# A change to a kernel

A Trainium2 kernel in Tile for eight cores. Each change is traced through the code before it is run; then its result is given, and at the end why.

## The inputs

From the reference program:

~~~python
kernel_name = 'mk_conv_preact_d1_conv_nchw128_1e71f8'
~~~

The reference program's inputs, by name, type and shape, before any split over the cores:

~~~text
x: bfloat16 [1, 128, 224, 224]
L0_conv_b_rel_table: bfloat16 [169, 4]
L0_conv_b_qkv_w: bfloat16 [384, 128]
L0_conv_b_proj_w: bfloat16 [128, 128]
L0_conv_b_proj_b: bfloat16 [128]
L0_conv_b_ln_g: bfloat16 [128]
L0_conv_b_ln_b: bfloat16 [128]
L0_conv_b_fc1_w: bfloat16 [512, 128]
L0_conv_b_fc1_b: bfloat16 [512]
L0_conv_b_fc2_w: bfloat16 [128, 512]
L0_conv_b_fc2_b: bfloat16 [128]
L0_conv_g_rel_table: bfloat16 [3969, 4]
L0_conv_g_qkv_w: bfloat16 [384, 128]
L0_conv_g_proj_w: bfloat16 [128, 128]
L0_conv_g_proj_b: bfloat16 [128]
L0_conv_g_ln_g: bfloat16 [128]
L0_conv_g_ln_b: bfloat16 [128]
L0_conv_g_fc1_w: bfloat16 [512, 128]
L0_conv_g_fc1_b: bfloat16 [512]
L0_conv_g_fc2_w: bfloat16 [128, 512]
L0_conv_g_fc2_b: bfloat16 [128]
~~~

## The kernel

This version passes the check below. Parts that the changes do not touch are left out, as marked.

~~~python
import numpy as np
import concourse.bass as bass
from concourse import mybir
BF = mybir.dt.bfloat16
F32 = mybir.dt.float32
AF = mybir.ActivationFunctionType
OP = mybir.AluOpType
ET = mybir.EngineType
ALL = [list(range(8))]
SQ = float(np.sqrt(32.0))
NF = 6272
SH = 25.0
LIM = 60.0
def input_shard_spec():
    return {}
def kernel(tc, ins, outs):
    nc = tc.nc
    act, vec, pool, pe, sp = nc.scalar, nc.vector, nc.gpsimd, nc.tensor, nc.sync
    pid = nc.partition_id()
    act.preload_act_table_set("natural_log_exp_and_others")
    W = {k[8:]: v for k, v in ins.items() if k != "x"}
    xf = ins["x"][:, :, :, :].rearrange("o c h w -> (o c) (h w)")
    xu = xf.rearrange("p (c u) -> p c u", u=392)
    of = outs[0][:, :, :, :].rearrange("o c h w -> (o c) (h w)")
# ... lines 25 to 39 left out
    cdat = np.concatenate([eye, eye - 1.0 / 128, np.tile(np.eye(32)[::-1], (4, 1)), np.ones((128, 32)),
# ... lines 41 to 43 left out
    Ts = nc.dram_tensor("Ts", [4 * 63 * 63], BF)
    G2 = [nc.dram_tensor(f"G2_{a}", [8, 128, 980], BF) for a in range(3)]
    KV = [nc.dram_tensor(f"KV_{a}", [8, 128, 3328], BF) for a in range(3)]
    R2 = [nc.dram_tensor(f"R2_{a}", [8, 128, 896], BF) for a in range(2)]
    R1 = nc.dram_tensor("R1", [8, 128, 128 * 28], BF)
    open_pools = []
    def enter(cm):
        open_pools.append(cm)
        return cm.__enter__()
    cst = enter(tc.tile_pool(name="cst", bufs=1))
    S_pool = enter(tc.tile_pool(name="S", bufs=2, space=bass.MemoryType.PSUM))
    A_pool = enter(tc.tile_pool(name="A", bufs=2, space=bass.MemoryType.PSUM))
    M_pool = enter(tc.tile_pool(name="M", bufs=2, space=bass.MemoryType.PSUM))
    def mt():
        return M_pool.tile([128, 512], F32, name="mt")
    def at():
        return A_pool.tile([128, 512], F32, name="at")
    def st():
        return S_pool.tile([128, 2, 512], F32, name="st")
    cb = cst.tile([128, 1042], BF, name="cb")
    gr = cst.tile([128, 128], F32, name="gr")
# ... lines 65 to 69 left out
    ytp = enter(tc.tile_pool(name="ytp", bufs=1))
    wplc = tc.tile_pool(name="wpl", bufs=1)
# ... lines 72 to 74 left out
    eps5 = cst.tile([128, 1], F32, name="eps5")
    vec.memset(eps5[:], 1e-5)
    def load_w(pf, wp):
        wn = wp.tile([128, 3, 128], BF, name="wn" + pf)
        act.dma_start(out=wn[:], in_=W[pf + "_qkv_w"][:, :].rearrange("(j o) i -> o j i", j=3))
        pw = wp.tile([128, 128], BF, name="pw" + pf)
        act.dma_start(out=pw[:], in_=W[pf + "_proj_w"][:, :])
        f1 = wp.tile([128, 4, 128], BF, name="f1" + pf)
        act.dma_start(out=f1[:], in_=W[pf + "_fc1_w"][:, :].rearrange("(j e) i -> e j i", j=4))
        f2 = wp.tile([128, 512], BF, name="f2" + pf)
        act.dma_start(out=f2[:], in_=W[pf + "_fc2_w"][:, :])
        v = wp.tile([128, 4], BF, name="v" + pf)
        for i, n in enumerate(["_proj_b", "_ln_g", "_ln_b", "_fc2_b"]):
            act.dma_start(out=v[:, i:i + 1], in_=W[pf + n][:].rearrange("(p o) -> p o", o=1))
        b1 = wp.tile([128, 4], BF, name="b1" + pf)
        act.dma_start(out=b1[:], in_=W[pf + "_fc1_b"][:].rearrange("(j p) -> p j", j=4))
        return wn, pw, f1, f2, v, b1
    def prep(pf, wp, wn, pw, f1, f2, v, b1):
        r = {}
        ps = mt()
# ... lines 95 to 97 left out
        w4 = cst.tile([128, 4, 128], BF, name="w4" + pf)
        vec.tensor_copy(w4[:], ps[:].rearrange("p (j f) -> p j f", j=4))
        r["q"], r["k"], r["v"], r["p"] = (w4[:, j, :] for j in range(4))
        ps = mt()
        for j in range(4):
            pe.matmul(ps[:, j * 128:(j + 1) * 128], f2[:, j * 128:(j + 1) * 128], ident, start=True, stop=True)
        w2t = wp.tile([128, 4, 128], BF, name="w2t" + pf)
        vec.tensor_copy(w2t[:], ps[:].rearrange("p (j f) -> p j f", j=4))
        ps = mt()
# ... lines 107 to 110 left out
        cbv = cst.tile([128, 1], F32, name="cbv" + pf)
        vec.tensor_copy(cbv[:], ps[:, 128:129])
        r["cb"] = cbv
        nhl = wp.tile([128, 2, 128], BF, name="nhl" + pf)
        mhl = cst.tile([128, 2, 128], BF, name="mhl" + pf)
        tf = wp.tile([128, 2, 128], F32, name="tf" + pf)
        vec.tensor_copy(tf[:, 0, :], ps[:, 0:128])
        gf = wp.tile([128, 4], F32, name="gf" + pf)
        vec.tensor_copy(gf[:], v[:])
        vec.tensor_scalar(out=tf[:, 1, :], in0=tf[:, 0, :], scalar1=gf[:, 1:2], scalar2=None, op0=OP.mult)
# ... lines 121 to 124 left out
        bc = wp.tile([128, 6, 128], BF, name="bc" + pf)
        on = wp.tile([128, 128], BF, name="on" + pf)
        vec.memset(on[:], 1.0)
        b1f = wp.tile([128, 4], F32, name="b1f" + pf)
# ... lines 129 to 137 left out
        cr = cst.tile([128, 128], F32, name="cr" + pf)
# ... lines 139 to 141 left out
    gs = cst.tile([128, 6], F32, name="gs")
# ... lines 143 to 146 left out
    one32 = cst.tile([128, 1], F32, name="one32")
    tiny = cst.tile([128, 1], F32, name="tiny")
    flg = cst.tile([128, 48], F32, name="flg")
    nbm = cst.tile([128, 1], F32, name="nbm")
    bex = cst.tile([128, 2], F32, name="bex")
    EB = [cst.tile([128, 4, 44, 32], BF, name="E1"), cst.tile([128, 4, 32, 32], BF, name="E2")]
    tn = wpl.tile([63, 63, 4], BF, name="tn")
    tt = wpl.tile([63, 4, 63], BF, name="tt")
    def load_weights():
        act.dma_start(out=tn[:], in_=W["g_rel_table"][:, :].rearrange("(u v) h -> u v h", u=63))
        pool.tensor_copy(tt[:], tn[:].rearrange("u v h -> u h v"))
        act.dma_start(out=Ts[:].rearrange("(h u v) -> u h v", h=4, u=63), in_=tt[:])
        for pf in "gb":
            raww[pf] = load_w(pf, wpl)
    def setup_weights(s1r):
        wb.update(prep("b", wpl, *raww["b"]))
        wg.update(prep("g", wpl, *raww["g"]))
        for nm in "qk":
            t = cst.tile([128, 2, 128], BF, name="wa" + nm)
# ... lines 166 to 172 left out
        bm = wpl.tile([63, 2], F32, name="bm")
        vec.tensor_reduce(out=bm[:, 0:1], in_=tt[:].rearrange("u h v -> u (h v)"), op=OP.max, axis=mybir.AxisListType.X)
        vec.tensor_reduce(out=bm[:, 1:2], in_=tt[:].rearrange("u h v -> u (h v)"), op=OP.min, axis=mybir.AxisListType.X)
        bmb = wpl.tile([63, 2, 128], BF, name="bmb")
# ... lines 177 to 183 left out
        vec.tensor_scalar(out=nbm[:], in0=bex[:, 0:1], scalar1=-1.0, scalar2=None, op0=OP.mult)
        for h in range(4):
            raw = s1r.tile([128, 60, 32], BF, name="ebraw", bufs=2)
            for r2 in range(4):
                sp.dma_start(out=raw[32 * r2:32 * r2 + 32, :, :], in_=bass.AP(Ts[:].tensor, h * 3969 + (3 - r2) * 63, [[1, 32], [63, 60], [1, 32]]))
            e = s1r.tile([128, 1920], BF, name="ebf", bufs=2)
# ... lines 190 to 197 left out
    def stage1(exact):
        y1c = tc.tile_pool(name="y1p", bufs=1)
        y1p = y1c.__enter__()
        Y1 = y1p.tile([128, 128, 49], BF, name="Y1")
        s1c = tc.tile_pool(name="s1", bufs=1)
        s1 = s1c.__enter__()
        s1rc = tc.tile_pool(name="s1r", bufs=3)
        s1r = s1rc.__enter__()
        xo = s1.tile([128, NF], BF, name="xo")
        for p in range(4):
            sp.dma_start(out=xo[:, p * 1568:(p + 1) * 1568], in_=xf[:, bass.ds(pid * NF + p * 1568, 1568)])
        if not exact:
            load_weights()
            stt = s1.tile([128, 16, vec.BN_STATS_DIM], F32, name="stt")
            for i in range(16):
                vec.bn_stats(stt[:, i, :], xo[:, i * 392:(i + 1) * 392])
            mv = s1.tile([128, 2], F32, name="mv")
            vec.bn_aggr(mv[:], stt[:])
            mine = s1.tile([128, 2], F32, name="mine")
            vec.tensor_copy(mine[:, 0:1], mv[:, 0:1])
            vec.scalar_tensor_tensor(out=mine[:, 1:2], in0=mv[:, 0:1], scalar=mv[:, 0:1], in1=mv[:, 1:2], op0=OP.mult, op1=OP.add)
            every = s1.tile([128, 8, 2], F32, name="every")
            with tc.collective(replica_groups=ALL, shared_outs=[every[:]], sems=1) as cc:
                (rs,) = cc.sems
                cc.remote_dma_broadcast_einops(every[:], mine[:], remote_sem=rs, repeat="R p f -> S p R f")
                cc.wait_inc(rs, 16, acquire=[every[:]])
            setup_weights(s1r)
            ps = mt()
# ... lines 226 to 232 left out
        xn = s1.tile([128, NF + 512], BF, name="xn")
# ... lines 234 to 241 left out
        qT = s1.tile([128, NF + 512], BF, name="qT")
        pool.memset(qT[:, NF:], 0.0)
        kT = s1.tile([128, NF + 512], BF, name="kT")
        pool.memset(kT[:, NF:], 0.0)
        V1 = s1.tile([128, 64, 128], BF, name="V1")
        O1 = s1.tile([128, NF], BF, name="O1")
        chunks = [(i * 512, min(512, NF - i * 512)) for i in range(13)]
        def qk(c):
            c0, n = chunks[c]
            ps = mt()
            pe.matmul(ps[:, :n], wb["q"], xn[:, c0:c0 + n], start=True, stop=True)
            vec.tensor_scalar(out=qT[:, c0:c0 + n], in0=ps[:, :n], scalar1=SQ, scalar2=None, op0=OP.mult)
            ps = mt()
            pe.matmul(ps[:, :n], wb["k"], xn[:, c0:c0 + n], start=True, stop=True)
            act.copy(kT[:, c0:c0 + n], ps[:, :n])
            yield
        def vg(g):
# ... lines 259 to 267 left out
            if g % 2:
                act.copy(dst, src)
            else:
                vec.tensor_copy(dst, src)
            yield
        def tail(c):
            c0, n = chunks[c]
            nj = n // 128
            ps = mt()
            pe.matmul(ps[:, :n], wb["p"], O1[:, c0:c0 + n], start=True, stop=False)
            pe.matmul(ps[:, :n], cmat, xn[:, c0:c0 + n], start=False, stop=True)
            yc = s1r.tile([128, 512], BF, name="yc")
            act.activation(yc[:, :n], ps[:, :n], AF.Identity, bias=wb["cb"][:])
            sq = s1r.tile([128, 512], BF, name="sq")
            vec.tensor_mul(sq[:, :n], yc[:, :n], yc[:, :n])
            yield
            pv = mt()
            for j in range(nj):
                pe.matmul(pv[:, j:j + 1], sq[:, j * 128:(j + 1) * 128], inv, start=True, stop=True)
            rs = s1r.tile([128, 8], F32, name="rs")
            act.activation(rs[:, 0:nj], pv[:, 0:nj], AF.Ln, bias=eps5[:])
            act.activation(rs[:, 4:4 + nj], rs[:, 0:nj], AF.Exp, scale=-0.5)
            yield
            pz = mt()
            for j in range(nj):
                for t in range(2):
                    pe.matmul(pz[:, j * 128:(j + 1) * 128], yc[:, j * 128:(j + 1) * 128], wb["m"][:, t, :], start=(t == 0), stop=(t == 1))
            for j in range(nj):
                vec.scalar_tensor_tensor(out=Y1[:, :, c0 // 128 + j], in0=pz[:, j * 128:(j + 1) * 128], scalar=rs[:, 4 + j:5 + j], in1=wb["c"][:], op0=OP.mult, op1=OP.add)
            yield
        braw = s1.tile([128, 49, 4], BF, name="braw")
        vec.memset(braw[:], 0.0)
        for w in range(2):
            for i1 in range(7):
                src = bass.AP(tb, i1 * 52, [[52, 7], [4, 7], [1, 28]])
                sp.dma_start(out=braw[64 * w:64 * w + 49, 7 * i1:7 * i1 + 7, :].rearrange("p a h -> p (a h)"), in_=src)
        if exact:
            B1 = s1.tile([128, 4, 8, 49], BF, name="B1")
            B1t = s1.tile([128, 4, 8, 49], BF, name="B1t")
            for i in range(8):
                pool.tensor_copy(B1[:, :, i, :], braw[:].rearrange("p q h -> p h q"))
                pool.tensor_copy(B1t[:, :, i, :], braw[:, ::-1, :].rearrange("p q h -> p h q"))
            for f, n in ((qk, 13), (vg, 16)):
                for c in range(n):
                    for _ in f(c):
                        pass
            for p in range(4):
                for hr in range(2):
# ... lines 316 to 318 left out
                    for hp in range(2):
                        S = st()
# ... lines 321 to 329 left out
                        mx = s1r.tile([128, 16], BF, name="mx1")
                        vec.tensor_reduce(out=mx[:].rearrange("p (a i) -> p a i", a=2), in_=S[:, :, 0:392].rearrange("p a (i t) -> p a i t", t=49), op=OP.max, axis=mybir.AxisListType.X)
                        d = s1r.tile([128, 16, 49], BF, name="dm1")
                        vec.tensor_tensor(out=d[:], in0=mx[:].unsqueeze(2).to_broadcast([128, 16, 49]), in1=dl49.unsqueeze(1).to_broadcast([128, 16, 49]), op=OP.mult)
                        dm.append(d)
                    for hp in range(2):
                        S = st()
# ... lines 337 to 347 left out
                        P = s1r.tile([128, 2, 392], BF, name="P1")
# ... lines 349 to 360 left out
                    for w in range(2):
                        lr = s1r.tile([128, 392], F32, name="lr")
                        act.activation(lr[:], sm[w][:, 0:392], AF.Ln)
                        rr = s1r.tile([128, 392], F32, name="rr")
# ... lines 365 to 371 left out
        else:
            bt = s1.tile([128, 676], BF, name="bt")
            sp.dma_start(out=bt[:], in_=bass.AP(tb, 0, [[0, 128], [1, 676]]))
            bx = s1.tile([128, 2], F32, name="bx")
# ... lines 376 to 378 left out
            nb1 = s1.tile([128, 1], F32, name="nb1")
# ... lines 380 to 382 left out
            Eb = s1.tile([128, 4, 8, 49], BF, name="Eb")
            es = s1.tile([128, 196], BF, name="es")
# ... lines 385 to 387 left out
            acc = s1.tile([128, 392], F32, name="acc")
            pool.memset(acc[:], 0.0)
            Pst = {}
            def sc(n):
                p, hr, hp = n // 4, n // 2 % 2, n % 2
                S = st()
# ... lines 394 to 402 left out
                P = s1r.tile([128, 2, 392], BF, name="P1", bufs=5)
# ... lines 404 to 406 left out
            def avn(n):
                p, q4 = n // 4, n % 4
                Ps = [Pst[n // 2 * 2], Pst[n // 2 * 2 + 1]]
                X = [at(), at()]
                for i in range(4):
                    for w in range(2):
                        for h in range(4):
                            o = (n % 2 * 4 + i) * 49
                            pe.matmul(X[w][32 * h:32 * h + 32, i * 49:(i + 1) * 49], V1[64 * w:64 * w + 49, p * 16 + q4 * 4 + i, 32 * h:32 * h + 32],
                                      Ps[h // 2][64 * w:64 * w + 49, h % 2, o:o + 49], start=True, stop=True, tile_position=(64 * w, 32 * h))
                for w in range(2):
                    for h in range(4):
                        pe.matmul(X[w][32 * h:32 * h + 32, 196:392], ones[64 * w:64 * w + 49, :], Ps[h // 2][64 * w:64 * w + 49, h % 2, n % 2 * 196:n % 2 * 196 + 196],
                                  start=True, stop=True, tile_position=(64 * w, 32 * h))
                lr = s1r.tile([128, 2, 196], F32, name="lr")
                for w in range(2):
                    act.activation(lr[:, w, :], X[w][:, 196:392], AF.Ln, bias=tiny[:])
                rr = s1r.tile([128, 2, 196], BF, name="rr")
                act.activation(rr[:], lr[:], AF.Exp, scale=-1.0)
                for w in range(2):
                    dst = O1[:, p * 1568:(p + 1) * 1568].rearrange("c (t q) -> c t q", q=32)[:, :, 8 * q4 + w:8 * q4 + 8:2].rearrange("c t i -> c i t")
                    vec.tensor_tensor(out=dst, in0=X[w][:, 0:196].rearrange("c (i t) -> c i t", i=4),
                                      in1=rr[:, w, :].rearrange("c (i t) -> c i t", i=4), op=OP.mult)
                lf = lr[:].rearrange("p w q -> p (w q)")
                t = s1r.tile([128, 392], F32, name="lr4", bufs=2)
                pool.tensor_mul(t[:], lf, lf)
                pool.tensor_mul(t[:], t[:], t[:])
                pool.tensor_tensor(out=acc[:], in0=acc[:], in1=t[:], op=OP.add)
# ... lines 435 to 442 left out
            def slot(g, left):
                act_j = sorted((j for j in jobs if j[0] <= g), key=lambda j: j[1])
                cum = rate = 0
                for j in act_j:
                    cum += j[2]
                    rate = max(rate, -(-cum // max((j[1] - g - 1) * 3 + left, 1)))
                for j in act_j[:max(rate, 1)]:
                    j[2] -= 1
                    next(j[3], None)
                    if j[2] == 0:
                        for _ in j[3]:
                            pass
                        jobs.remove(j)
            with tc.manual_schedule(engines={ET.PE, ET.Activation, ET.DVE}):
                for c in range(4):
# ... lines 458 to 466 left out
                slot(16, 1)
                avn(15)
                live = [j[3] for j in sorted(jobs, key=lambda j: j[1])]
                run = []
                while live or run:
                    if live and len(run) < 3:
                        run.append(live.pop(0))
                    run = [j for j in run if next(j, 0) is None]
                vec.tensor_reduce(out=flg[:, 33:34], in_=acc[:], op=OP.max, axis=mybir.AxisListType.X)
                vec.tensor_scalar(out=flg[:, 33:34], in0=flg[:, 33:34], scalar1=LIM ** -3, scalar2=None, op0=OP.mult)
        s1rc.__exit__(None, None, None)
        s1c.__exit__(None, None, None)
        y2c = tc.tile_pool(name="y2p", bufs=1)
        y2p = y2c.__enter__()
        Ysend = y2p.tile([128, 8, 20, 49], BF, name="Ysend")
        for s in range(8):
            eng = (vec.tensor_copy, pool.tensor_copy, act.copy)[s % 3]
            eng(Ysend[:, s, :, :], Y1[:, 18 * (s // 2):18 * (s // 2) + 20, :])
        Yr = y2p.tile([128, 8, 980], BF, name="Yr")
        Yt = ytp.tile([128, 20, 8, 49], BF, name="Yt")
        with tc.collective(replica_groups=ALL, shared_outs=[Yr[:]] + [g[:, :, :] for g in G2], sems=4) as cc:
            sems = cc.sems
            cc.remote_dma_broadcast_einops(Yr[:], Ysend[:].rearrange("p s c u -> p s (c u)"), remote_sem=sems[0], rearrange="R p S f -> S p R f")
            for i, cs in enumerate((73, 91, 108)):
                cc.remote_dma_broadcast_einops(G2[i][:, :, :], Y1[:, cs:cs + 20, :].rearrange("p c u -> p (c u)"), remote_sem=sems[1 + i], repeat="R p f -> S R p f")
            cc.wait_inc(sems[0], 16, acquire=[Yr[:]])
            for i in range(3):
                cc.wait_inc(sems[1 + i], 16, acquire=[G2[i][:, :, :]])
        for r in range(8):
            eng = (vec.tensor_copy, act.copy)[r in (1, 4)]
            eng(Yt[:, :, r, :], Yr[:, r, :].rearrange("p (c u) -> p c u", u=49))
        y2c.__exit__(None, None, None)
        y1c.__exit__(None, None, None)
        return Yt
    def stage2(exact, Yt0):
        pools2 = []
        def enter2(cm):
            pools2.append(cm)
            return cm.__enter__()
        kvp = enter2(tc.tile_pool(name="kvp", bufs=4))
        pp = enter2(tc.tile_pool(name="pp", bufs=7))
        p2 = enter2(tc.tile_pool(name="p2", bufs=1))
        kv1 = enter2(tc.tile_pool(name="kv1", bufs=2))
        rp = enter2(tc.tile_pool(name="rp", bufs=2))
        if exact:
            Wk = p2.tile([128, 47, 32], BF, name="Wk")
            Wk2 = p2.tile([128, 35, 32], BF, name="Wk2")
            Wq = p2.tile([128, 47, 32], BF, name="Wq")
            Wq2 = p2.tile([128, 35, 32], BF, name="Wq2")
            Wf = rp.tile([128, 63 * 32], BF, name="Wf", bufs=1)
            for h in range(4):
                sp.dma_start(out=Wf[32 * h:32 * h + 32, :].rearrange("p (u j) -> p u j", j=32), in_=bass.AP(Ts[:].tensor, h * 3969, [[1, 32], [63, 63], [1, 32]]))
            vec.tensor_copy(Wk[:].rearrange("p u j -> p (u j)"), Wf[:, bass.ds(half * 512, 1504)])
            vec.tensor_copy(Wk2[:].rearrange("p u j -> p (u j)"), Wf[:, bass.ds(pid * 128, 1120)])
            Wg = rp.tile([128, 63 * 32], BF, name="Wg", bufs=1)
            pool.tensor_copy(Wg[:], Wf[:, ::-1])
            vec.tensor_copy(Wq[:].rearrange("p u j -> p (u j)"), Wg[:, bass.ds((half * -512) + 512, 1504)])
            vec.tensor_copy(Wq2[:].rearrange("p u j -> p (u j)"), Wg[:, bass.ds((pid * -128) + 896, 1120)])
        yflat = Yt0[:].rearrange("p c r u -> p (c r u)")
        Yq1 = p2.tile([128, 3584], BF, name="Yq1")
        Y0 = p2.tile([128, 7, 1024], BF, name="Y0")
        yqv = yflat[:, bass.ds(arow * 112 + half * 3584, 3584)].rearrange("p (r b j) -> p r j b", r=16, b=7)
        yq1v = Yq1[:].rearrange("p (r j b) -> p r j b", r=16, j=32)
        y0s = [yflat[:, bass.ds(arow * 112 + 3584 * r, 3584)].rearrange("p (r b j) -> p r b j", r=16, b=7) for r in range(2)]
        y0v = Y0[:].rearrange("p b (r j) -> p r b j", r=32)
        for r in range(2):
            vec.tensor_copy(y0v[:, 16 * r:16 * r + 16, 0], y0s[r][:, :, 0])
        vec.tensor_copy(yq1v[:, :, :, 0], yqv[:, :, :, 0])
        for b in range(1, 7):
            for r in range(2):
                pool.tensor_copy(y0v[:, 16 * r:16 * r + 16, b], y0s[r][:, :, b])
        xr1 = zo1 = p2.tile([128, 128, 28], BF, name="zo1")
        sp.dma_start(out=xr1[:], in_=xu[:, :, bass.ds(pid * 28, 28)])
        O2 = p2.tile([128, 3584], BF, name="O2")
        cxs = [p2.tile([128, 4, 2, 128], BF, name=f"cx{i}") for i in range(2)]
        for t in cxs:
            vec.memset(t[:], 0.0)
        rcv = Y0[:].rearrange("p b n -> p (b n)").rearrange("p (r f) -> p r f", r=8)
        DEL = (56, 168, 672)
        bk = (pid * 7) // 8
        units1 = {}
        rows2 = {}
        wins2 = {}
        cxi = [0]
        def g_k(src, kt):
            for t in range(2):
                for hp in range(2):
                    ps = mt()
                    pe.matmul(ps[:], wa["k"][:, hp, :], src[:, 512 * t:512 * t + 512], start=True, stop=True)
                    if hp:
                        act.activation(kt[:, hp, t * 512:(t + 1) * 512], ps[:], AF.Identity, bias=one32[:])
                    else:
                        vec.tensor_scalar(out=kt[:, hp, t * 512:(t + 1) * 512], in0=ps[:], scalar1=one32[:], scalar2=None, op0=OP.add)
                yield
        def g_v(src, vt):
            for t in range(2):
                ps = mt()
                for j in range(4):
                    kb = 4 * t + j
                    pe.matmul(ps[:, j * 128:(j + 1) * 128], src[:, 128 * kb:128 * kb + 128], wg["v"], start=True, stop=True)
                dst, sr = vt[:, t * 4:t * 4 + 4, :], ps[:].rearrange("p (j f) -> p j f", j=4)
                if t:
                    vec.tensor_copy(dst, sr)
                else:
                    act.copy(dst, sr)
            yield
        lock, cur = [], [None]
        def idle(n):
            for _ in range(n):
                yield
        def g_sq(kt):
            sq = rp.tile([128, 2, 1024], BF, name="ksq", bufs=1)
            vec.tensor_mul(sq[:], kt, kt)
            lock.append(cur[0])
            return sq
        def g_rep(kt, sq, rep):
            nb = rp.tile([128, 2, 1024], BF, name="knb", bufs=1)
            for t in range(2):
                for hp in range(2):
                    ps = mt()
                    pe.matmul(ps[:], blk64, sq[:, hp, t * 512:(t + 1) * 512], start=True, stop=True)
                    if hp:
                        act.copy(nb[:, hp, t * 512:(t + 1) * 512], ps[:])
                    else:
                        vec.tensor_copy(nb[:, hp, t * 512:(t + 1) * 512], ps[:])
                yield
            m = rp.tile([128, 2, 512], mybir.dt.uint16, name="kmask", bufs=1)
            r1 = sq[:, :, 0:512]
            vec.tensor_tensor(out=m[:], in0=nb[:, :, 0:512], in1=nb[:, :, 512:1024], op=OP.is_gt)
            yield
            vec.tensor_copy(r1, kt[:, :, 512:1024])
            vec.copy_predicated(r1, m[:], kt[:, :, 0:512])
            yield
            vec.tensor_tensor(out=nb[:, :, 0:512], in0=nb[:, :, 0:512], in1=nb[:, :, 512:1024], op=OP.max)
            yield
            src = r1
            for n, dst in ((256, sq[:, :, 512:768]), (128, rep)):
                vec.tensor_tensor(out=m[:, :, 0:n], in0=nb[:, :, 0:n], in1=nb[:, :, n:2 * n], op=OP.is_gt)
                vec.tensor_copy(dst, src[:, :, n:2 * n])
                vec.copy_predicated(dst, m[:, :, 0:n], src[:, :, 0:n])
                if n == 128:
                    lock.clear()
                yield
                if n > 128:
                    vec.tensor_tensor(out=nb[:, :, 0:n], in0=nb[:, :, 0:n], in1=nb[:, :, n:2 * n], op=OP.max)
                src = dst
        def g_shift(kt, rep, qa, n, qt, proj, wq):
            nb = n // 128
            cx = cxs[cxi[0] % 2]
            cxi[0] += 1
            for qb in range(0, nb, 1 if exact else 2):
                if exact:
                    mx = rp.tile([128, 4, 2], F32, name="mx2")
                    for h in range(4):
                        hp, hh = h // 2, h % 2
                        for t in range(2):
                            ps = mt()
                            for r1 in range(4):
                                o = (15 - 4 * qb - r1 + 16 * t if n == 512 else 3 - r1 + 16 * t) * 32
                                pe.matmul(ps[32 * r1:32 * r1 + 32, :], ident[32 * h:32 * h + 32, 32 * h:32 * h + 32], wq[32 * h:32 * h + 32, o:o + 512],
                                          start=True, stop=False, tile_position=(32 * h, 32 * r1))
                            pe.matmul(ps[:], qa[64 * hh:64 * hh + 64, hp, qb * 128:(qb + 1) * 128], kt[64 * hh:64 * hh + 64, hp, t * 512:(t + 1) * 512],
                                      start=False, stop=True, tile_position=(64 * hh, 0))
                            vec.tensor_reduce(out=mx[:, h, t:t + 1], in_=ps[:], op=OP.max, axis=mybir.AxisListType.X)
                    vec.tensor_tensor(out=mx[:, :, 0], in0=mx[:, :, 0], in1=mx[:, :, 1], op=OP.max)
                    vec.tensor_copy(cx[:, qb, :, 32:65:32], mx[:, :, 0].rearrange("p (a b) -> p a b", a=2))
                else:
                    nq = min(2, nb - qb)
                    pss = [mt(), mt()]
                    for i in range(nq):
                        for hp in range(2):
                            for hh in range(2):
                                o = (2 * i + hp) * 128
                                pe.matmul(pss[hh][:, o:o + 128], qa[64 * hh:64 * hh + 64, hp, (qb + i) * 128:(qb + i + 1) * 128],
                                          rep[64 * hh:64 * hh + 64, hp, :], start=True, stop=True, tile_position=(64 * hh, 0))
                    for hh in range(2):
                        vec.tensor_reduce(out=cx[:, qb:qb + nq, :, 32 + 32 * hh], in_=pss[hh][:, 0:256 * nq].rearrange("p (i a k) -> p i a k", a=2, k=128),
                                          op=OP.max, axis=mybir.AxisListType.X)
                yield
            for hp in range(2):
                ps = mt()
                for qb in range(nb):
                    pe.matmul(ps[:, qb * 128:(qb + 1) * 128], wa["q"][:, hp, :], proj(qb), start=True, stop=False)
                    pe.matmul(ps[:, qb * 128:(qb + 1) * 128], cx[:, qb, hp, :], nident, start=False, stop=True)
                act.copy(qt[:, hp, 0:n], ps[:, 0:n])
            yield
        def prep1(b):
            kt = kv1.tile([128, 2, 1024], BF, name="kt1")
            vt = kv1.tile([128, 8, 128], BF, name="vt1", bufs=3)
            qa = kv1.tile([128, 2, 512], BF, name="qa1")
            qt = kv1.tile([128, 2, 512], BF, name="qt1")
            yq = Yq1[:].rearrange("p (r j b) -> p r j b", r=16, j=32)[:, :, :, b]
            rep = kv1.tile([128, 2, 128], BF, name="rep1")
            yield from g_k(Y0[:, b, :], kt)
            if not exact:
                sq = g_sq(kt[:])
            for hp in range(2):
                ps = mt()
                pe.matmul(ps[:], wa["q"][:, hp, :], yq, start=True, stop=True)
                act.copy(qa[:, hp, :], ps[:])
            yield
            yield from g_v(Y0[:, b, :], vt)
            units1[b] = (kt, vt, qt)
            if not exact:
                yield from g_rep(kt[:], sq, rep[:])
                pass
            yield from g_shift(kt, rep, qa, 512, qt, lambda qb: yq[:, 4 * qb:4 * qb + 4, :], Wq[:].rearrange("p u j -> p (u j)") if exact else None)
        def rowkv(a):
            yt = ytp.tile([128, 20, 8, 49], BF, name="Yt")
            for r in range(8):
                sp.dma_start(out=yt[:, :, r, :], in_=G2[a][r, :, :].rearrange("p (c u) -> p c u", u=49))
            yf = yt[:].rearrange("p c r u -> p (c r u)")
            yw = rp.tile([128, 1024], BF, name="yw2", bufs=1)
            yq = rp.tile([128, 896], BF, name="yq2", bufs=3)
            yield
            pool.tensor_copy(yw[:, 0:992].rearrange("p (r j) -> p r j", r=31),
                             yf[:, bass.ds(bk * 32 + DEL[a], 6944)].rearrange("p (r j) -> p r j", r=31)[:, :, 0:32])
            pool.tensor_copy(yw[:, 992:1024], yf[:, bass.ds(bk * 32 + (DEL[a] + 6944), 32)])
            pool.tensor_copy(yq[:].rearrange("p (r j b) -> p r j b", r=4, j=32),
                             yf[:, bass.ds(pid * 896 + DEL[a], 896)].rearrange("p (r b j) -> p r j b", r=4, b=7))
            xr = rp.tile([128, 128, 7], BF, name="xr2", bufs=3)
            sp.dma_start(out=xr[:], in_=xu[:, :, bass.ds(pid * 7 + (224 + 56 * a), 7)])
            pool.tensor_tensor(out=xr[:], in0=xr[:], in1=wg["c"][:].unsqueeze(2).to_broadcast([128, 128, 7]), op=OP.add)
            kv = kvp.tile([128, 3328], BF, name="kv2")
            yield from g_k(yw[:], kv[:, 0:2048].rearrange("p (a n) -> p a n", a=2))
            yield from g_v(yw[:], kv[:, 2048:3072].rearrange("p (k f) -> p k f", k=8))
            rep = kv[:, 3072:3328].rearrange("p (a n) -> p a n", a=2)
            if exact:
                vec.memset(rep, 0.0)
            else:
                sq = g_sq(kv[:, 0:2048].rearrange("p (a n) -> p a n", a=2))
                yield from g_rep(kv[:, 0:2048].rearrange("p (a n) -> p a n", a=2), sq, rep)
            with tc.collective(replica_groups=ALL, shared_outs=[KV[a][:, :, :]], sems=1) as cc:
                (s0,) = cc.sems
                cc.remote_dma_broadcast_einops(KV[a][:, :, :], kv[:], remote_sem=s0, repeat="R p f -> S R p f")
                cc.wait_inc(s0, 16, acquire=[KV[a][:, :, :]])
            rows2[a] = dict(yq=yq, xr=xr)
            yield
        kvs = {}
        def load2(m):
            kvs[m] = kvp.tile([128, 3328], BF, name="kv2")
            act.dma_start(out=kvs[m][:], in_=KV[m // 7][m % 7 + 1, :, :])
            yield
        def prep2(m):
            a, b = m // 7, m % 7
            kv = kvs.pop(m)
            kt = kv[:, 0:2048].rearrange("p (a n) -> p a n", a=2)
            vt = kv[:, 2048:3072].rearrange("p (k f) -> p k f", k=8)
            qa = kvp.tile([128, 2, 128], BF, name="qa2", bufs=2)
            qt = kvp.tile([128, 2, 128], BF, name="qt2")
            yq = rows2[a]["yq"][:].rearrange("p (r j b) -> p r j b", r=4, j=32)[:, :, :, b]
            ps = mt()
            for hp in range(2):
                pe.matmul(ps[:, hp * 128:(hp + 1) * 128], wa["q"][:, hp, :], yq, start=True, stop=True)
            act.copy(qa[:], ps[:, 0:256].rearrange("p (a n) -> p a n", a=2))
            wins2[m] = (kt, vt, qt)
            yield
            yield from g_shift(kt, kv[:, 3072:3328].rearrange("p (a n) -> p a n", a=2), qa, 128, qt, lambda qb: yq,
                               Wq2[:].rearrange("p u j -> p (u j)") if exact else None)
        def g_tail(Osl, rsl, n, emit):
# ... lines 727 to 730 left out
            yc = rp.tile([128, 512], BF, name="yc")
            act.activation(yc[:, :n], ps[:, :n], AF.Identity, bias=wg["cb"][:])
            sq = rp.tile([128, 512], BF, name="sq")
# ... lines 734 to 739 left out
            rs = rp.tile([128, 8], F32, name="rs")
# ... lines 741 to 749 left out
        def addc():
            for c in range(0, 128, 16):
                pool.tensor_tensor(out=xr1[:, c:c + 16], in0=xr1[:, c:c + 16], in1=wg["c"][:, c:c + 16].unsqueeze(2).to_broadcast([128, 16, 28]), op=OP.add)
                yield
        def tail1():
            for c in range(7):
                def emit(j, pz, rs, c=c):
                    u = c * 4 + j
                    vec.scalar_tensor_tensor(out=zo1[:, :, u], in0=pz, scalar=rs, in1=xr1[:, :, u], op0=OP.mult, op1=OP.add)
                yield from g_tail(O2[:, c * 512:(c + 1) * 512], Yq1[:, c * 512:(c + 1) * 512], 512, emit)
            with tc.collective(replica_groups=ALL, shared_outs=[R1[:, :, :]], sems=1) as cc:
                (s0,) = cc.sems
                cc.remote_dma_broadcast_einops(R1[:, :, :], zo1[:].rearrange("p c u -> p (c u)"), remote_sem=s0, repeat="R p f -> S R p f")
                cc.wait_inc(s0, 16, acquire=[R1[:, :, :]])
            yield
        def out_chunk(land, i, c0, nc_, u, u0):
            stg = rp.tile([128, 8, 224], BF, name="stg")
            sp.dma_start(out=stg[:], in_=land[:, :, 224 * i:224 * i + 224].rearrange("r p f -> p r f"))
            yield
            yield
            yield
            asm = rp.tile([128, 1792], BF, name="asm1")
            vec.tensor_copy(asm[:].rearrange("p (c r u) -> p c r u", r=8, u=u), stg[:].rearrange("p r (c u) -> p c r u", u=u))
            sp.dma_start(out=ou[:, c0:c0 + nc_, u0:u0 + 8 * u], in_=asm[:].rearrange("p (c u) -> p c u", u=8 * u))
        def out1():
            for i in range(16):
                yield from out_chunk(R1[:, :, :], i, 8 * i, 8, 28, 0)
        def out2(a):
            for i in range(4):
                yield from out_chunk(R2[a][:, :, :], i, 32 * i, 32, 7, 224 + 56 * a)
        def tail2(a):
            d = rows2[a]
            zo = rp.tile([128, 128, 7], BF, name="zo2")
            for c0, n in ((0, 512), (512, 384)):
                def emit(j, pz, rs, c0=c0):
                    u = c0 // 128 + j
                    vec.scalar_tensor_tensor(out=zo[:, :, u], in0=pz, scalar=rs, in1=d["xr"][:, :, u], op0=OP.mult, op1=OP.add)
# ... lines 787 to 789 left out
            with tc.collective(replica_groups=ALL, shared_outs=[land], sems=1) as cc:
                (s0,) = cc.sems
                cc.remote_dma_broadcast_einops(land, zf, remote_sem=s0, repeat="R p f -> S p R f" if a == 2 else "R p f -> S R p f")
                cc.wait_inc(s0, 16, acquire=[land])
            if a == 2:
                for i in range(4):
                    cs = slice(32 * i, 32 * i + 32)
                    asm = rp.tile([128, 1792], BF, name="asm1")
# ... lines 798 to 804 left out
        def emit_S(g, hp):
            ph, b, k = groups[g]
            S = st()
            kt, vt, qt = wins2[b] if ph else units1[b]
            kbs = [4 * k + 3 - j for j in range(4)] if ph else [k]
            if exact:
                wt = (Wk2 if ph else Wk)[:].rearrange("p u j -> p (u j)")
                for r2 in range(4):
                    for hh in range(2):
                        h = 2 * hp + hh
                        o = (31 - 4 * kbs[0] - r2) * 32
                        pe.matmul(S[32 * r2:32 * r2 + 32, hh, :], i4[32 * h:32 * h + 32, :], wt[32 * h:32 * h + 32, o:o + 512], start=True, stop=False,
                                  tile_position=(32 * h, 32 * r2))
            n = 512 // len(kbs)
            for j, kb in enumerate(kbs):
                for hh in range(2):
                    pe.matmul(S[:, hh, j * n:(j + 1) * n], kt[64 * hh:64 * hh + 64, hp, kb * 128:(kb + 1) * 128], qt[64 * hh:64 * hh + 64, hp, :],
                              start=not exact, stop=(not exact) or j == len(kbs) - 1, tile_position=(64 * hh, 0))
            P = pp.tile([128, 2, 512], BF, name="P2")
            act.activation(P[:], S[:], AF.Exp, bias=0.0 if exact else -SH)
            if not exact:
                o = (28 - 4 * kbs[0]) * 32
                (pool if hp else vec).tensor_tensor(out=P[:], in0=P[:], in1=EB[ph][:, 2 * hp:2 * hp + 2, :, :].rearrange("p h u j -> p h (u j)")[:, :, o:o + 512], op=OP.mult)
            state[g, hp] = P
        def emit_AV(g):
            ph, b, k = groups[g]
            Ps = [state.pop((g, 0)), state.pop((g, 1))]
            if ph == 0:
# ... lines 833 to 840 left out
                if k == 7:
                    lr = rp.tile([128, 512], F32, name="lr", bufs=1)
# ... lines 843 to 845 left out
                    rr = rp.tile([128, 512], BF, name="rr")
# ... lines 847 to 849 left out
            else:
                d = rows2[b // 7]
                if b % 7 == 0 and k == 0:
                    d["O"] = rp.tile([128, 896], BF, name="O3")
# ... lines 854 to 857 left out
                for j in range(4):
                    kb = 4 * k + 3 - j
                    for isum in range(2):
                        for h in range(4):
                            pe.matmul(av[32 * h:32 * h + 32, isum * 128:isum * 128 + 128], ones if isum else vt[:, kb, 32 * h:32 * h + 32],
                                      Ps[h // 2][:, h % 2, j * 128:(j + 1) * 128], start=(k == 0 and j == 0 and isum == 0), stop=(k == 1 and j == 3 and isum == 1),
                                      tile_position=(0, 32 * h))
                if k == 1:
                    lr = rp.tile([128, 512], F32, name="lr", bufs=1)
                    act.activation(lr[:, 0:128], av[:, 128:256], AF.Ln, bias=tiny[:])
                    if not exact:
                        vec.tensor_reduce(out=flg[:, 7 + b:8 + b], in_=lr[:, 0:128], op=OP.max, axis=mybir.AxisListType.X, apply_absolute_value=True)
                    rr = rp.tile([128, 512], BF, name="rr")
                    act.activation(rr[:, 0:128], lr[:, 0:128], AF.Exp, scale=-1.0)
                    vec.tensor_tensor(out=d["O"][:].rearrange("p (r j b) -> p r j b", r=4, j=32)[:, :, :, b % 7],
                                      in0=av[:, 0:128].rearrange("p (r j) -> p r j", r=4), in1=rr[:, 0:128].rearrange("p (r j) -> p r j", r=4), op=OP.mult)
        jobs = []
        for b in range(1, 7):
            jobs.append([8 * (b - 1), 8 * b, 9 if exact else 15, prep1(b)])
        for a in range(3):
            jobs.append([4 + 8 * a, (32, 54, 68)[a], 5 if exact else 12, rowkv(a)])
        for m in range(21):
            jobs.append([52 + 2 * m if m > 3 else 44 + m, 53 + 2 * m if m > 3 else 48 + m, 1, load2(m)])
            jobs.append([54 + 2 * m, 56 + 2 * m, 3, prep2(m)])
        jobs.append([20, 52, 8, addc()])
        jobs.append([58, 70, 22, tail1()])
        jobs.append([75, 97, 48, out1()])
        for a in range(2):
            jobs.append([72 + 14 * a, 79 + 14 * a, 7, tail2(a)])
        jobs.append([85, 96, 12, out2(0)])
        def slot(g, left):
            act_j = sorted((j for j in jobs if j[0] <= g), key=lambda j: j[1])
            cum = 0
            rate = 0
            for j in act_j:
                cum += j[2]
                n = max((j[1] - g - 1) * 3 + left, 1)
                rate = max(rate, -(-cum // n))
            for _ in range(rate):
                live = [j for j in act_j if j[2] > 0]
                if not live:
                    break
                j = next((x for x in live if lock and x is lock[0]), live[0])
                cur[0] = j
                j[2] -= 1
                try:
                    next(j[3])
                except StopIteration:
                    j[2] = 0
                if j[2] == 0:
                    for _ in j[3]:
                        pass
                    jobs.remove(j)
        NG = len(groups)
        with tc.manual_schedule(engines={ET.PE, ET.Activation, ET.DVE}):
            wps = at()
            def warm(n):
                for _ in range(n):
                    pe.matmul(wps[:], ident, cb[:, 0:512], start=True, stop=True)
            warm(2)
            for i, _ in enumerate(prep1(0)):
                warm(3)
                if i == 2:
                    act.copy(yq1v[:, :, :, 1:7], yqv[:, :, :, 1:7])
            for g in range(NG):
                emit_S(g, 0)
# ... lines 924 to 930 left out
            emit_AV(NG - 1)
            for j in jobs:
                for _ in j[3]:
                    pass
            if not exact:
                vec.tensor_reduce(out=fm[:, 0:1], in_=flg[:], op=OP.max, axis=mybir.AxisListType.X)
                with tc.collective(replica_groups=ALL, shared_outs=[fa[:]], sems=1) as cc:
                    (s0,) = cc.sems
                    cc.remote_dma_broadcast_einops(fa[:], fm[:], remote_sem=s0, repeat="R p f -> S p R f")
                    cc.wait_inc(s0, 16, acquire=[fa[:]])
            for _ in tail2(2):
                pass
# ... lines 943 to 946 left out
    fm = cst.tile([128, 4], F32, name="fm")
    vec.memset(fm[:], 0.0)
    fa = cst.tile([128, 8, 4], F32, name="fa")
    fr = cst.tile([128, 128], BF, name="fr")
    f1 = cst.tile([128, 2], F32, name="f1")
    fi = cst.tile([1, 1], mybir.dt.int32, name="fi")
# ... lines 953 to 955 left out
    vec.tensor_reduce(out=f1[:, 0:1], in_=fa[:], op=OP.max, axis=mybir.AxisListType.XY)
    vec.tensor_scalar(out=f1[:, 1:2], in0=f1[:, 0:1], scalar1=LIM, scalar2=None, op0=OP.is_le)
    vec.tensor_scalar(out=fr[:], in0=ones[:, 0:1].to_broadcast([128, 128]), scalar1=f1[:, 1:2], scalar2=None, op0=OP.mult)
    ps = mt()
    pe.matmul(ps[:, 0:1], fr[:], ones[:, 0:1], start=True, stop=True)
    vec.tensor_scalar(out=fi[:], in0=ps[0:1, 0:1], scalar1=-1.0, scalar2=128.0, op0=OP.mult, op1=OP.add)
# ... lines 962 to 967 left out
~~~

## The check

Each version is built for the chip and then run in the instruction-level simulator with its race detector on. The run must end, and the outputs must be finite and agree with the reference within bounds. A version can fail by a data race, a semaphore race, a deadlock, NaN or inf, wrong values, a read of memory that it has not written, or a refusal by the build. The simulator fills memory that was never written with NaN and refuses most reads of bytes that still belong to an earlier tile. Tile gives a tile its slot at its first write; tiles of one tag take their slots in the order in which the code first writes them, while other ready work may be reordered; a deadlock over slots is found when the kernel is built.

## Change 1, to the kernel above

~~~diff
--- before.py
+++ after.py
@@ -273,7 +273,8 @@
         def tail(c):
             c0, n = chunks[c]
             nj = n // 128
-            ps = mt()
+            last = c > 8 and not exact
+            ps = at() if last else mt()
             pe.matmul(ps[:, :n], wb["p"], O1[:, c0:c0 + n], start=True, stop=False)
             pe.matmul(ps[:, :n], cmat, xn[:, c0:c0 + n], start=False, stop=True)
             yc = s1r.tile([128, 512], BF, name="yc")
@@ -288,13 +289,44 @@
             act.activation(rs[:, 0:nj], pv[:, 0:nj], AF.Ln, bias=eps5[:])
             act.activation(rs[:, 4:4 + nj], rs[:, 0:nj], AF.Exp, scale=-0.5)
             yield
-            pz = mt()
+            pz = st()[:, 0, :] if last else mt()
             for j in range(nj):
                 for t in range(2):
                     pe.matmul(pz[:, j * 128:(j + 1) * 128], yc[:, j * 128:(j + 1) * 128], wb["m"][:, t, :], start=(t == 0), stop=(t == 1))
             for j in range(nj):
                 vec.scalar_tensor_tensor(out=Y1[:, :, c0 // 128 + j], in0=pz[:, j * 128:(j + 1) * 128], scalar=rs[:, 4 + j:5 + j], in1=wb["c"][:], op0=OP.mult, op1=OP.add)
             yield
+        Yt = ytp.tile([128, 20, 8, 49], BF, name="Yt")
+        UA = 36
+        NA, NB = 160 * UA, 160 * (49 - UA)
+        ysA = xo[:, 0:NA].rearrange("p (s c u) -> p s c u", s=8, c=20)
+        yrA = kT[:, 0:NA].rearrange("p (s f) -> p s f", s=8)
+        ysB = qT[:, 0:NB].rearrange("p (s c u) -> p s c u", s=8, c=20)
+        yrB = qT[:, NB:2 * NB].rearrange("p (s f) -> p s f", s=8)
+        def send_a():
+            for s in range(8):
+                eng = (vec.tensor_copy, pool.tensor_copy)[s in (1, 4, 7)]
+                eng(ysA[:, s], Y1[:, 18 * (s // 2):18 * (s // 2) + 20, 0:UA])
+            with tc.collective(replica_groups=ALL, shared_outs=[yrA], sems=1) as cc:
+                (s0,) = cc.sems
+                cc.remote_dma_broadcast_einops(yrA, ysA.rearrange("p s c u -> p s (c u)"), remote_sem=s0, rearrange="R p S f -> S p R f")
+                cc.wait_inc(s0, 16, acquire=[yrA])
+        def send_b():
+            for s in range(8):
+                eng = (vec.tensor_copy, act.copy)[s in (2, 5)]
+                eng(ysB[:, s], Y1[:, 18 * (s // 2):18 * (s // 2) + 20, UA:49])
+            with tc.collective(replica_groups=ALL, shared_outs=[yrB] + [g[:, :, :] for g in G2], sems=4) as cc:
+                sems = cc.sems
+                cc.remote_dma_broadcast_einops(yrB, ysB.rearrange("p s c u -> p s (c u)"), remote_sem=sems[0], rearrange="R p S f -> S p R f")
+                for i, cs in enumerate((73, 91, 108)):
+                    cc.remote_dma_broadcast_einops(G2[i][:, :, :], Y1[:, cs:cs + 20, :].rearrange("p c u -> p (c u)"), remote_sem=sems[1 + i], repeat="R p f -> S R p f")
+                cc.wait_inc(sems[0], 16, acquire=[yrB])
+                for i in range(3):
+                    cc.wait_inc(sems[1 + i], 16, acquire=[G2[i][:, :, :]])
+            for yr, u0, u1 in ((yrA, 0, UA), (yrB, UA, 49)):
+                for r in range(8):
+                    eng = (vec.tensor_copy, act.copy)[r in (1, 4)]
+                    eng(Yt[:, :, r, u0:u1], yr[:, r, :].rearrange("p (c u) -> p c u", u=u1 - u0))
         braw = s1.tile([128, 49, 4], BF, name="braw")
         vec.memset(braw[:], 0.0)
         for w in range(2):
@@ -467,35 +499,21 @@
                 slot(16, 1)
                 avn(15)
                 live = [j[3] for j in sorted(jobs, key=lambda j: j[1])]
-                run = []
+                run, sent = [], False
                 while live or run:
-                    if live and len(run) < 3:
+                    if not sent and len(live) + len(run) <= 4:
+                        send_a()
+                        sent = True
+                    if live and len(run) < 3 and (sent or len(live) > 4):
                         run.append(live.pop(0))
                     run = [j for j in run if next(j, 0) is None]
                 vec.tensor_reduce(out=flg[:, 33:34], in_=acc[:], op=OP.max, axis=mybir.AxisListType.X)
                 vec.tensor_scalar(out=flg[:, 33:34], in0=flg[:, 33:34], scalar1=LIM ** -3, scalar2=None, op0=OP.mult)
+        if exact:
+            send_a()
+        send_b()
         s1rc.__exit__(None, None, None)
         s1c.__exit__(None, None, None)
-        y2c = tc.tile_pool(name="y2p", bufs=1)
-        y2p = y2c.__enter__()
-        Ysend = y2p.tile([128, 8, 20, 49], BF, name="Ysend")
-        for s in range(8):
-            eng = (vec.tensor_copy, pool.tensor_copy, act.copy)[s % 3]
-            eng(Ysend[:, s, :, :], Y1[:, 18 * (s // 2):18 * (s // 2) + 20, :])
-        Yr = y2p.tile([128, 8, 980], BF, name="Yr")
-        Yt = ytp.tile([128, 20, 8, 49], BF, name="Yt")
-        with tc.collective(replica_groups=ALL, shared_outs=[Yr[:]] + [g[:, :, :] for g in G2], sems=4) as cc:
-            sems = cc.sems
-            cc.remote_dma_broadcast_einops(Yr[:], Ysend[:].rearrange("p s c u -> p s (c u)"), remote_sem=sems[0], rearrange="R p S f -> S p R f")
-            for i, cs in enumerate((73, 91, 108)):
-                cc.remote_dma_broadcast_einops(G2[i][:, :, :], Y1[:, cs:cs + 20, :].rearrange("p c u -> p (c u)"), remote_sem=sems[1 + i], repeat="R p f -> S R p f")
-            cc.wait_inc(sems[0], 16, acquire=[Yr[:]])
-            for i in range(3):
-                cc.wait_inc(sems[1 + i], 16, acquire=[G2[i][:, :, :]])
-        for r in range(8):
-            eng = (vec.tensor_copy, act.copy)[r in (1, 4)]
-            eng(Yt[:, :, r, :], Yr[:, r, :].rearrange("p (c u) -> p c u", u=49))
-        y2c.__exit__(None, None, None)
         y1c.__exit__(None, None, None)
         return Yt
     def stage2(exact, Yt0):
@@ -524,6 +542,9 @@
             vec.tensor_copy(Wq2[:].rearrange("p u j -> p (u j)"), Wg[:, bass.ds((pid * -128) + 896, 1120)])
         yflat = Yt0[:].rearrange("p c r u -> p (c r u)")
         Yq1 = p2.tile([128, 3584], BF, name="Yq1")
+        cxs = [p2.tile([128, 4, 2, 128], BF, name=f"cx{i}") for i in range(2)]
+        for t in cxs:
+            pool.memset(t[:], 0.0)
         Y0 = p2.tile([128, 7, 1024], BF, name="Y0")
         yqv = yflat[:, bass.ds(arow * 112 + half * 3584, 3584)].rearrange("p (r b j) -> p r j b", r=16, b=7)
         yq1v = Yq1[:].rearrange("p (r j b) -> p r j b", r=16, j=32)
@@ -538,9 +559,6 @@
         xr1 = zo1 = p2.tile([128, 128, 28], BF, name="zo1")
         sp.dma_start(out=xr1[:], in_=xu[:, :, bass.ds(pid * 28, 28)])
         O2 = p2.tile([128, 3584], BF, name="O2")
-        cxs = [p2.tile([128, 4, 2, 128], BF, name=f"cx{i}") for i in range(2)]
-        for t in cxs:
-            vec.memset(t[:], 0.0)
         rcv = Y0[:].rearrange("p b n -> p (b n)").rearrange("p (r f) -> p r f", r=8)
         DEL = (56, 168, 672)
         bk = (pid * 7) // 8
@@ -671,21 +689,24 @@
                 yield from g_rep(kt[:], sq, rep[:])
                 pass
             yield from g_shift(kt, rep, qa, 512, qt, lambda qb: yq[:, 4 * qb:4 * qb + 4, :], Wq[:].rearrange("p u j -> p (u j)") if exact else None)
-        def rowkv(a):
+        def rowload(a):
             yt = ytp.tile([128, 20, 8, 49], BF, name="Yt")
             for r in range(8):
                 sp.dma_start(out=yt[:, :, r, :], in_=G2[a][r, :, :].rearrange("p (c u) -> p c u", u=49))
-            yf = yt[:].rearrange("p c r u -> p (c r u)")
+            xr = rp.tile([128, 128, 7], BF, name="xr2", bufs=3)
+            sp.dma_start(out=xr[:], in_=xu[:, :, bass.ds(pid * 7 + (224 + 56 * a), 7)])
+            rows2[a] = dict(yt=yt, xr=xr)
+            yield
+        def rowkv(a):
+            yf = rows2[a]["yt"][:].rearrange("p c r u -> p (c r u)")
+            xr = rows2[a]["xr"]
             yw = rp.tile([128, 1024], BF, name="yw2", bufs=1)
             yq = rp.tile([128, 896], BF, name="yq2", bufs=3)
-            yield
             pool.tensor_copy(yw[:, 0:992].rearrange("p (r j) -> p r j", r=31),
                              yf[:, bass.ds(bk * 32 + DEL[a], 6944)].rearrange("p (r j) -> p r j", r=31)[:, :, 0:32])
             pool.tensor_copy(yw[:, 992:1024], yf[:, bass.ds(bk * 32 + (DEL[a] + 6944), 32)])
             pool.tensor_copy(yq[:].rearrange("p (r j b) -> p r j b", r=4, j=32),
                              yf[:, bass.ds(pid * 896 + DEL[a], 896)].rearrange("p (r b j) -> p r j b", r=4, b=7))
-            xr = rp.tile([128, 128, 7], BF, name="xr2", bufs=3)
-            sp.dma_start(out=xr[:], in_=xu[:, :, bass.ds(pid * 7 + (224 + 56 * a), 7)])
             pool.tensor_tensor(out=xr[:], in0=xr[:], in1=wg["c"][:].unsqueeze(2).to_broadcast([128, 128, 7]), op=OP.add)
             kv = kvp.tile([128, 3328], BF, name="kv2")
             yield from g_k(yw[:], kv[:, 0:2048].rearrange("p (a n) -> p a n", a=2))
@@ -875,7 +896,8 @@
         for b in range(1, 7):
             jobs.append([8 * (b - 1), 8 * b, 9 if exact else 15, prep1(b)])
         for a in range(3):
-            jobs.append([4 + 8 * a, (32, 54, 68)[a], 5 if exact else 12, rowkv(a)])
+            jobs.append([(2, 28, 46)[a], (3, 29, 47)[a], 1, rowload(a)])
+            jobs.append([(12, 38, 54)[a], (32, 54, 68)[a], 5 if exact else 12, rowkv(a)])
         for m in range(21):
             jobs.append([52 + 2 * m if m > 3 else 44 + m, 53 + 2 * m if m > 3 else 48 + m, 1, load2(m)])
             jobs.append([54 + 2 * m, 56 + 2 * m, 3, prep2(m)])
@@ -917,7 +939,7 @@
             warm(2)
             for i, _ in enumerate(prep1(0)):
                 warm(3)
-                if i == 2:
+                if i == 8:
                     act.copy(yq1v[:, :, :, 1:7], yqv[:, :, :, 1:7])
             for g in range(NG):
                 emit_S(g, 0)
~~~

### Trace

1. Hunks in order.
 - `tail`: for c = 9..12 on the non-exact path, `ps` comes from `at()` and `pz` from bank 0 of an `st()` tile.
 - New `send_a`/`send_b`: staging in `xo[:, 0:5760]` and `qT[:, 0:2080]`, landing in `kT[:, 0:5760]` and `qT[:, 2080:4160]`; sems 1 and 4; `Yt` filled in `send_b`.
 - Drain loop: issues `send_a` once at most four jobs remain; `y2p` removed.
 - `cxs`: moved earlier, memset on Pool.
 - `rowkv` split: `rowload` owns tags `Yt` and `xr2`; `rowkv` loses its first yield.
 - Job table: `rowload` at (2, 28, 46), `rowkv` at (12, 38, 54) instead of (4, 12, 20).
 - `act.copy(yq1v...)`: moved from i == 2 to i == 8.

2. Shapes. UA = 36, NA = 160*36 = 5760, NB = 160*13 = 2080. `xo` has 6272 columns; `kT` and `qT` have 6784, so 5760 and 4160 fit. `ysA[:, s]` is [128, 20, 36] against `Y1[:, c:c+20, 0:36]`; the last start is 18*3 = 54, which ends at 74 of 128. These are SBUF copies on DVE and Pool, legal for both.

3. Can `send_a` read Y1 columns not yet written? `tail(c)` writes u = 4c..4c+3, so u 0..35 belong to c = 0..8. Chunk 9 starts at 4608 and reaches past 4704, the start of p = 3 in O1, so tails 9..12 need `avn(15)` and are still in `live`. A fifth job is popped while `len(live) > 4`; then four stay and `run` drains. At 4 + 0 `send_a` is emitted. The line `len(live) + len(run) <= 4` closes this, given deadline order in the omitted job table.

4. Are `kT`, `qT` and `xo` still wanted? The last readers on the non-exact path, on left-out lines, are the q/k score work of `sc`, all before `avn(15)`, and the normalisation before it. Collectives declare `shared_outs=[yrA]` and acquire it, so the landing is tracked as the former `Yr` was. `ysB` ends at 2080 where `yrB` begins, so source and landing are disjoint.

5. PSUM in the late tails. `ps` holds one bank, read by `act.activation`; `pz` is [128, 512] inside one bank of `st()`. Each 128-column group opens with t == 0 and closes with t == 1 before the next opens, so the bank-wide clearing of written-bits that the Trainium skill's PSUM page describes breaks no open sum.

6. Does the copy at i == 8 happen on both paths? Non-exact `prep1(0)` yields 2+1+1+7+3 = 14 times. Exact yields 2+1+1+4+1 = 9, indices 0..8, so i == 8 is the last one and still precedes `prep1(1)`. Closed.

7. Tag `Yt`, bufs=1. Does `rowload(1)` come before `rowkv(0)` has issued its reads? Every slot with live work runs at least one step, and the formula assumes three slots per group. `prep1(2)` takes 15 steps from g = 8 and ends about g = 12, so `rowkv(0)` starts near 13, its Pool reads well before 28. `rowkv(1)` starts at 38 or 39, before `rowload(2)` at 46. The lock from `prep1(1)` holds `rowload(0)` only to about g = 3. `rowkv` now yields 11 times against a count of 12; StopIteration sets the count to 0. Closed.

8. Tag `kv2` in `kvp`, bufs=4, is shared by `rowkv` (`kv = kvp.tile([128, 3328], BF, name="kv2")`) and `load2` (`kvs[m] = kvp.tile([128, 3328], BF, name="kv2")`). Does moving `rowkv(2)` from start 20 to start 54 alter the order of first writes? `load2(0..3)` have starts 44..47 and deadlines 48..51, always ahead of `rowkv(2)` with deadline 68. The work released before 54 is about 6*15 + 2*12 + 8 + 4 + 3 = 129 steps, against 162 slots; the jobs due by then finish, and `rowkv(2)` is not eligible earlier. First writes therefore run kv(0), kv(1), L0, L1, L2, L3, kv(2).

9. With four slots: kv(0), kv(1), L0, L1 take them; L2 and L3 take those of kv(0) and kv(1) after their broadcasts. All four then hold L0..L3. kv(2) is the seventh and needs one of these released.

10. When are L0's last readers emitted? Phase 0 has 7 blocks of 8 groups, g = 0..55, and window m uses g = 56+2m and 57+2m, matching the `prep2` deadline 56+2m. L0 supplies `kt` to `emit_S` at 56 and 57, and `vt` to `emit_AV` of group 57, after that. At g = 54 `prep2(0)` (deadline 56) takes three steps. At g = 55 `rowkv(2)` is the earliest live job: `prep2(1)` opens at 56 and `tail1` at 58. So its first step is emitted at g = 55, before group 57's AV.

11. That first step runs `g_k`, whose first trip writes kv(2) by `vec.tensor_scalar(out=kt[:, hp, ...` and then by `act.activation(kt[:, hp, ...`. All this is inside `tc.manual_schedule(engines={ET.PE, ET.Activation, ET.DVE})`, so DVE and ACT must perform these writes where the code puts them. Could later window work slip ahead? No: window 0 needs `act.activation(P[:], S[:], AF.Exp...)`, on ACT after the blocked write, and its hp = 0 multiply on DVE (`pool if hp else vec`) likewise. The PE reads of L0 in `emit_AV` need those P tiles.

12. The cycle: the kv(2) write waits for the release of L0 (or L1..L3, later still); the release waits for AV of window 0; that waits for Exp and multiply queued behind the kv(2) write. Previously `rowkv(2)` could begin at 20, before the loads at 44, so kv(2) was third in the tag; and `load2(4)` at 60 waits just long enough for window 0 to end. The new start 54 breaks that count.

13. Remaining places. `xr2` has bufs=3 for three rows. `cxs` memsets on Pool precede DVE's writes to the same tiles through tracked accesses. The sum of space cannot be formed with parts left out.

14. Weighing: staging and PSUM reuse close. The slot cycle on `kv2` follows from the printed job table on every schedule allowed, provided the left-out main loop gives about three slots a group as the formula states. The expected failure is a slot deadlock found while the kernel is built.

Verdict before the run: it deadlocks (chance of passing: 7 in 100).

### Result

The version deadlocked.

~~~text
concourse.bass_interp.DeadlockException: Deadlock detected!
Tile mt_4726 (needed by I-4727, InstMatmult from kernel.py::573) is waiting for a slot of tag 'mt' (without tag= or offset=, a tile's tag is its name) of pool 'M' (bufs=2); all of that tag's slots are held by mt_4714, mt_4717.
Tile kv2_4713 (needed by I-4719, InstActivation from kernel.py::575) is waiting for a slot of tag 'kv2' (without tag= or offset=, a tile's tag is its name) of pool 'kvp' (bufs=4); all of that tag's slots are held by kv2_4499, kv2_4507, kv2_4515, kv2_4525.
If the tiles on a line above must be live at the same time, raise bufs= for their tag or give some of them another tag.
Core 0, ins I-4724, InstActivation from kernel.py::845 deadlocked waiting for instruction I-4719, InstActivation from kernel.py::575 to start in instruction I-4724
Core 0, ins I-4725, InstTensorTensor from kernel.py::848 deadlocked waiting for instruction I-4724, InstActivation from kernel.py::845 to complete in instruction I-4725
Core 0, ins I-4728, InstTensorScalarPtr from kernel.py::577 deadlocked waiting for instruction I-4727, InstMatmult from kernel.py::573 to complete in instruction I-4728
Core 0, ins I-4728, InstTensorScalarPtr from kernel.py::577 deadlocked waiting for instruction I-4716, InstTensorScalarPtr from kernel.py::577 to start in instruction I-4728
Core 0, ins I-4730, InstMatmult from kernel.py::573 deadlocked waiting for instruction I-4727, InstMatmult from kernel.py::573 to start in instruction I-4730
Core 0, ins I-4731, InstActivation from kernel.py::575 deadlocked waiting for instruction I-4730, InstMatmult from kernel.py::573 to complete in instruction I-4731
Core 0, ins I-4731, InstActivation from kernel.py::575 deadlocked waiting for instruction I-4724, InstActivation from kernel.py::845 to start in instruction I-4731
Core 0, ins I-4731, InstActivation from kernel.py::575 deadlocked waiting for instruction I-4727, InstMatmult from kernel.py::573 to start in instruction I-4731
[cut]
~~~

## Trying a fix

Steps 8 to 12 found this fault. `kv2_4713`, kv(2), is the seventh `kv2` tile; the four named holders are L0 to L3. `I-4719` is its blocked write, and `I-4724`, likely window 0's Exp, queues behind it. The message is cut.

~~~diff
--- before.py
+++ after.py
@@ -897,6 +897,6 @@
             jobs.append([8 * (b - 1), 8 * b, 9 if exact else 15, prep1(b)])
         for a in range(3):
-            jobs.append([(2, 28, 46)[a], (3, 29, 47)[a], 1, rowload(a)])
-            jobs.append([(12, 38, 54)[a], (32, 54, 68)[a], 5 if exact else 12, rowkv(a)])
+            jobs.append([(2, 20, 32)[a], (3, 21, 33)[a], 1, rowload(a)])
+            jobs.append([(12, 22, 34)[a], (32, 38, 44)[a], 5 if exact else 12, rowkv(a)])
         for m in range(21):
             jobs.append([52 + 2 * m if m > 3 else 44 + m, 53 + 2 * m if m > 3 else 48 + m, 1, load2(m)])
~~~

The deadlines 38 and 44 finish `rowkv(1)` and `rowkv(2)` before `load2(0)` opens at 44, so L1, L2 and L3 take slots whose broadcasts are already issued. Each `rowload` still precedes its `rowkv` and follows the previous row's reads of `Yt`: at most 83 steps bring `rowkv(1)` to its first step, against 96 slots by g = 32. No space is added. The risks are the left-out loop's slot count and a hidden fault in the early exchange. Chance of passing: 77 in 100.

The patched version passed the check.

The run confirms that the new order builds and passes in the simulator; it was not run on a chip. The result does not show whether the run also took the exact path. The patch cures the fault. It gives up part of the lead of the loads: from start to start, `rowload(1)` and `rowload(2)` now have 2 groups, against 10 and 8. "at most 83 steps" counts 75 steps and 8 idle slots. `I-4724` is not window 0's Exp: the numbers between `I-4719` and `I-4724` leave room for two tiles and two matmuls, as one call of `emit_S` makes in phase 0, where a call for a window's group makes eight matmuls. Window 0's Exp comes later on the same queue. That count and the deadlines' effect guess at the left-out main loop's slots.

## Why change 1 failed

The rule, from the check's text and the message: tiles of one tag get slots in the order of their first writes, and a write waits until a slot is free; under `tc.manual_schedule` the instructions queued behind it on the same engine, here ACT and DVE, wait too. In the passing kernel `rowkv(2)` could start at 20, ahead of the loads from 44 on, so kv(2) came third and never waited for a window's reads.

On a chip. The build stops while the instructions are being ordered, so no program exists and nothing reaches a chip.

The trace in hindsight. The forecast was right, by the right cause. Steps 8 to 12 decided it. Recounted: 6*15 + 2*12 + 8 + 4 + 3 = 129, 54*3 = 162, `prep1(0)` yields 14 or 9, `rowkv` yields 11. Steps 8 and 10 rested on the left-out `groups` definition and main loop; the message fits their placement, since the blocked `g_k` write stands just ahead of a phase 0 Exp, and so ahead of every window's Exp. Steps 3 and 4 rested on left-out score and job lines; the patched version passes with `send_a` and `send_b` unchanged, which bears them out for the check.

To carry over. When a job's start or deadline moves, list the first writes of every tag it shares with other jobs in the new order, and check that the write after the last free slot does not stand, on an in-order engine, before the readers that free one or before an instruction that those readers wait for.
